# A change to a kernel

A Trainium2 kernel in raw Bass. Each change is traced through the code before it is run; then its result is given, and at the end why.

## The inputs

From the reference program:

~~~python
kernel_name = 'mk_gps_d1_gnn_r8_34b063'
~~~

The reference program's inputs, by name, type and shape:

~~~text
x: float32 [6250, 256]
src: int32 [206250]
dst: int32 [206250]
L0_gnn_W: float32 [256, 256]
L0_gnn_b: float32 [256]
L0_mix_w_qkv: float32 [1536, 256]
L0_mix_w_out: float32 [256, 512]
L0_mix_b_out: float32 [256]
L0_ffn_gate_w: float32 [256, 8]
L0_ffn_gate_b: float32 [8]
L0_ffn_w1: float32 [8, 256, 1024]
L0_ffn_b1: float32 [8, 1024]
L0_ffn_w2: float32 [8, 1024, 256]
L0_ffn_b2: float32 [8, 256]
~~~

## The kernel

This version passes the check below. Parts that the changes do not touch are left out, as marked.

~~~python
import concourse.bass as bass
import numpy as np
from concourse import mybir
from collections import namedtuple
from contextlib import ExitStack
F32 = mybir.dt.float32
F32R = mybir.dt.float32r
F16 = mybir.dt.float16
BF16 = mybir.dt.bfloat16
I32 = mybir.dt.int32
ALU = mybir.AluOpType
ACT = mybir.ActivationFunctionType
AX = mybir.AxisListType
P = 128
# ... lines 15 to 18 left out
NB = -(-N // P)
NPAD = NB * P
LAST = N - (NB - 1) * P
EP = -(-E // P)
TAIL = E - (P - 1) * EP
HT = 16
NBE = NB + NB % 2
LOW = 64
HIGH = NPAD // LOW
HS = -(-EP // HT)
NT = HS * HT
HBUF = 4
HFIRST = 11
HLEAD = 2
ROW = 125
NROW = E // ROW
SC = 15
SP_ = NROW // SC
assert ROW * NROW == E and SC * SP_ == NROW and EP >= TAIL > 0
# ... lines 38 to 47 stand in the diff
DH = 64
INNER = H * DH
IC = INNER // P
NE = 8
FF = 1024
FC = FF // P
CAP = -(-5 * N // (4 * NE))
CT = -(-CAP // P)
CROWS = CT * P
CLAST = CAP - (CT - 1) * P
CEVEN = -(-CAP // 2) * 2
HSCALE = 2048.0
TOKW = 2 * D
NQ = NB // 2
EPS = 1e-5
KV_C = 22
H_LATE = {KV_C: (21, 22, 23, *range(24, 35)), KV_C + 1: (*range(35, 40), *range(9)), NQ: (9, 10, 11, *range(40, NB))}
# ... lines 65 to 85 left out
def build(nc, x, src, dst, gnn_w, gnn_b, w_qkv, w_out, b_out, gate_w, gate_b, w1, b1, w2, b2, out):
    ctx = ExitStack()
    def sb(name, shape, dt=F32):
        return ctx.enter_context(nc.sbuf_tensor(name, shape, dt))
# ... lines 90 to 93 left out
    src_pad = dram("src_pad", (E + SLOT,), I32)
    xnT_rows = dram("xnT_rows", ((NQ + 1) * P, 4 * D), F16)
    tok_rows = dram("tok_rows", (NPAD, TOKW))
    early = ExitStack()
    def room(stack, name, shape, dt=F32):
        return stack.enter_context(nc.sbuf_tensor(name, shape, dt, side="right"))
    reg_a = room(early, "reg_a", [P, NB * D])
    reg_c = room(early, "reg_c", [P, 8800])
    reg_e = room(early, "reg_e", [P, 4416])
    reg_w = room(early, "reg_w", [P, 4096])
    early.close()
    hid_hi, hid_lo = (room(ctx, f"hid_{n}", [P, FC, CROWS], F32R) for n in ("hi", "lo"))
    w1_hi, w1_lo = (room(ctx, f"w1_{n}", [P, DC, FF], F32R) for n in ("hi", "lo"))
    w2_hi, w2_lo = (room(ctx, f"w2_{n}", [P, FC, D], F32R) for n in ("hi", "lo"))
    xT_hi, xT_lo = (room(ctx, f"xT_{n}", [P, DC, CROWS], F32R) for n in ("hi", "lo"))
    y_fine, y_nan = (room(ctx, f"y_{n}", [P, D], I32) for n in ("fine", "nan"))
    reg_b = sb("reg_b", [P, NB * D])
    reg_d = sb("reg_d", [P, 3328])
# ... lines 112 to 118 stand in the diff
    o += (RING + 1) * HIN
    assert o <= NB * D
    WN = DC * FF
    h_all = reg_b[:, :].bitcast(F16).rearrange("p (t d) -> p t d", t=NB)
    w1_raw = reg_b[:, 0:WN].rearrange("p (c f) -> p c f", c=DC)
    w2_raw = reg_b[:, WN:2 * WN].rearrange("p (f d) -> p f d", f=FC)
    GXN = CT * TOKW
    gx = [reg_b[:, 2 * WN + k * GXN:2 * WN + (k + 1) * GXN].rearrange("p (c d) -> p c d", c=CT) for k in range(2)]
    dst_rows = reg_b[:, 0:NB * ROW].rearrange("p (b j) -> p b j", b=NB)
    o = NB * ROW
    wkv_sq = reg_b[:, o:o + 1024].bitcast(BF16).rearrange("p (c e) -> p c e", c=DC)
    o += 2048
    g = o + (P + 2 * NBE) * 8
    gw_f = reg_b[:, g:g + 512].rearrange("p (c d) -> p c d", c=DC)
    gw_sq = reg_b[:, g + 512:g + 768].bitcast(BF16).rearrange("p (c d) -> p c d", c=DC)
    gw_inv = reg_b[:, g + 1024:g + 1024 + D]
    assert g + 1024 + D <= NB * D
    head_oh = reg_b[0:SP_, o:g].bitcast(F16)
    head_lo = head_oh[:, 0:P * 16].rearrange("p (t v) -> p t v", t=16)
    head_eq, head_lt = (head_oh[:, (P + k * NBE) * 16:(P + (k + 1) * NBE) * 16].rearrange("p (t v) -> p t v", t=16)
                        for k in range(2))
    src_raw = reg_c[:, 0:NT].bitcast(I32)
    lo16, hi16 = (reg_c[:, k * NT:(k + 1) * NT].bitcast(F16).rearrange("p (t w) -> p t w", w=2) for k in range(2))
# ... lines 142 to 145 left out
    for _ in range(HBUF):
        oh_lo.append(reg_c[:, o:o + LOW * HT // 2].bitcast(F16).rearrange("p (t v) -> p t v", t=HT))
        o += LOW * HT // 2
        oh_hi.append(reg_c[:, o:o + HIGH * HT // 2].bitcast(F16).rearrange("p (t v) -> p t v", t=HT))
# ... lines 150 to 153 left out
    lo_ring = [reg_c[:, k * LON:(k + 1) * LON].bitcast(F16).rearrange("p (t v) -> p t v", t=CHUNK)
               for k in range(RING + 1)]
    o = (RING + 1) * LON
    agg_lo = reg_c[:, o:o + 2 * D].rearrange("p (m d) -> p m d", m=2)
    o += 2 * D
    key_t = [reg_c[:, o + k * SLOT:o + (k + 1) * SLOT].bitcast(F16).rearrange("p (w j) -> p w j", w=2) for k in range(2)]
    o += 2 * SLOT
    x_keys = reg_c[:, o:o + SLOT].bitcast(F16).rearrange("p (w j) -> p w j", w=2)
    o += SLOT
    kT_all = [reg_c[:, o + 2 * k * SLOT:o + 2 * (k + 1) * SLOT].bitcast(F16).rearrange("p (w t u) -> p w t u", w=2, u=2)
              for k in range(3)]
    kT, x_kT = kT_all[0:2], kT_all[2]
    o += 6 * SLOT
    x_src, x_lo = (reg_c[:, o + j * SLOT:o + (j + 1) * SLOT].bitcast(I32) for j in range(2))
    o += 2 * SLOT
    key_i = reg_c[:, o:o + 2 * SLOT].bitcast(I32).rearrange("p (w j) -> p w j", w=2)
    o += 2 * SLOT
    key_off = reg_c[:, o:o + SLOT]
    o += SLOT
# ... lines 173 to 176 left out
    slot_src = reg_d[:, 0:NB * SLOT].bitcast(I32).rearrange("p (b j) -> p b j", b=NB)
    wkv_nat = reg_e[:, 0:2048].rearrange("p (c d) -> p c d", c=8)
    wkv_f = reg_e[:, 0:2048].rearrange("p (c e) -> p c e", c=DC)
    wout_nat = reg_e[:, 2048:3072].rearrange("p (c d) -> p c d", c=DC)
    b1_nat = reg_e[0:NE * FC, 3072:3200]
    kv_mean = reg_e[:, 3200:3232]
    sq = reg_e[:, 0:2048].rearrange("p (m d) -> p m d", m=2)
    k_sb = reg_e[:, 2048:3072].rearrange("p (m d) -> p m d", m=2)
    v_sb = reg_e[:, 3072:4096].rearrange("p (m d) -> p m d", m=2)
    r_sb = reg_e[:, 0:1024].rearrange("p (c d) -> p c d", c=IC)
    bd_sb = reg_e[:, 2048:2560].rearrange("p (c d) -> p c d", c=IC)
    agg_s, g_s, relu_h, mixed = (reg_e[:, k * 2 * D:(k + 1) * 2 * D].rearrange("p (m d) -> p m d", m=2)
                                  for k in range(4))
    tok_t = reg_e[:, 2048:2048 + 2 * TOKW].rearrange("p (m d) -> p m d", m=2)
    mix_f, mix_sq = relu_h, reg_e[:, 1536:1792].bitcast(BF16).rearrange("p (c d) -> p c d", c=DC)
    mix_inv = reg_e[:, 2560:2560 + D]
    xn2T = reg_e[:, 3072:3584].rearrange("p (m d) -> p m d", m=2)
# ... lines 194 to 200 stand in the diff
    utri = sb("utri", [P, P])
    utri16, ones16 = sb("utri16", [P, P], F16), sb("ones16", [P, P], F16)
    ones = sb("ones", [P, P], BF16)
    zeros16 = sb("zeros16", [1, 512], F16)
    zeros32 = sb("zeros32", [P, D])
    iota_128 = sb("iota_128", [P, P])
    iota_64 = sb("iota_64", [P, NE * CT])
    rev_8 = sb("rev_8", [P, NE])
    node_0 = sb("node_0", [P, NB])
    node_1 = sb("node_1", [P, NB])
    valid = sb("valid", [P, 1])
    eps = sb("eps", [P, 1])
    head_raw, head_i = sb("head_raw", [SP_, 16], I32), sb("head_i", [SP_, 16], I32)
    head_l16, head_h16 = sb("head_l16", [SP_, 16, 2], F16), sb("head_h16", [SP_, 16, 2], F16)
    row_f, row_i = sb("row_f", [P, NB]), sb("row_i", [P, NB], I32)
# ... lines 216 to 227 left out
    wkv_hl = reg_w[:, 0:2048].bitcast(F16).rearrange("p (l c e) -> p l c e", l=2, c=DC)
    wq, woutT = (reg_w[:, k:k + 1024].rearrange("p (c d) -> p c d", c=IC) for k in (2048, 3072))
    mix_hl = sb("mix_hl", [P, 2, DC, D], F16)
# ... lines 231 to 238 left out
    xnT_t = sb("xnT_t", [P, 2, 2, D], F16)
    x_t = sb("x_t", [P, 2, D])
    hid_full += [b_[:, :, :].rearrange("p m d -> p (m d)") for b_ in (x_t, xn_t)]
    gw_hl = x_t[:, :, :].rearrange("p m d -> p (m d)").bitcast(F16).rearrange("p (l c d) -> p l c d", l=2, c=DC)
    hist_sb = sb("hist_sb", [LOW, HIGH])
    routed = sb("routed", [P, NE], F16)
# ... lines 245 to 263 left out
    r_hot = small(NE).bitcast(F16).rearrange("p (m e) -> p m e", m=2)
    r_top, r_first, r_sum, r_prb, r_pos, r_drop, r_base, r_place, r_low, r_high = (small(2) for _ in range(10))
    r_slot, r_low_i, r_high_i = (small(2).bitcast(I32) for _ in range(3))
    bank = [ctx.enter_context(nc.psum_tensor(f"bank{k}", [P, 512], F32)) for k in range(8)]
# ... lines 268 to 278 left out
    tile_ps = [bank[k] for k in (2, 5, 6, 3)]
    key_ps = bank[4][:, 0:2 * TILES].rearrange("p (w t) -> p w t", w=2)
# ... lines 281 to 305 left out
    passed, base_set, kv_v = sem("passed"), sem("base_set"), sem("kv_v")
    key_set, key_ready, key_out, tiles_set, tile_ready, tile_out = (
        sem(n) for n in ("key_set", "key_ready", "key_out", "tiles_set", "tile_ready", "tile_out"))
    agg_done, agg_half, agg_out = sem("agg_done"), sem("agg_half"), sem("agg_out")
    x_pool, x_in_s, x_dve, x_key, x_keyT, x_keyT_out, x_tiles, x_tile, x_tile_out, x_done = (
        sem(n) for n in ("x_pool", "x_in_s", "x_dve", "x_key", "x_keyT", "x_keyT_out", "x_tiles", "x_tile",
# ... lines 312 to 315 left out
    bd_zero = sem("bd_zero")
# ... lines 317 to 341 left out
    Finish = namedtuple("Finish", "x xnT agg g relu mixed tok xn2T junk ss nr nc rn sd2 rstd bn mv log diff eq exp cum hot "
                        "top first sum prb pos drop base place low high slot low_i high_i low_hot high_val "
# ... lines 344 to 351 left out
    def place_of(n):
        first = next(places)
        for _ in range(n - 1):
            next(places)
        return reg_a[:, first:first + n]
    def one(n):
        return place_of(n).rearrange("p (m d) -> p m d", m=1)
    last_fin = Finish(
        one(D), place_of(D).bitcast(F16).rearrange("p (l m d) -> p l m d", l=2, m=1), one(D), one(D), one(D), one(D),
        one(TOKW), one(D), [place_of(D)], *(place_of(1) for _ in range(6)), [place_of(6)], one(2),
        *(one(NE) for _ in range(5)), place_of(NE // 2).bitcast(F16).rearrange("p (m e) -> p m e", m=1),
# ... lines 363 to 369 left out
    def main_phase(eng, gnn, prepare, first, second, tail):
        for b in range(3):
            gnn(b, b % 2, lambda place: prepare(b, place))
        def pairs(with_rounds):
            def pair(q):
                gnn(q * 2 + 3, 1, lambda place: first(q, place), with_rounds)
# ... lines 376 to 399 left out
    def apart(eng):
        eng.sem_inc(passed, 1)
    def rounds_of(eng, b):
        return [eng.value_load(more_at[0:1, ds(b + n, 1)], min_val=0, max_val=XMAX) for n in range(2)]
    def more_rounds(eng, rounds, work):
        if rounds:
            first, last = rounds
            with eng.If(first < last):
                with eng.Fori(first, last) as r:
                    work(r)
    def sum_part(s):
        return range((s - 1) * NB // (SLOTS - 1), s * NB // (SLOTS - 1)) if s else range(0)
    def last_block(b):
        return fixed(b, NB - 1)
    def h_tiles(q, half):
        first = sum(len(t) for p, t in H_LATE.items() if p < q)
        cut = H_TILES if q == NQ else len(H_LATE[q]) // 2
        return [(first + j, t) for j, t in enumerate(H_LATE[q]) if (j >= cut) == half]
# ... lines 418 to 439 left out
    def columns(g):
        t0, n = GROUPS[g]
        return slice(t0 * P, min((t0 + n) * P, CEVEN))
# ... lines 443 to 449 left out
    def _(sp):
# ... lines 451 to 469 left out
        sp.dma_start(src_pad[E:E + SLOT].rearrange("(p j) -> p j", p=1), src[0:SLOT].rearrange("(p j) -> p j", p=1)
# ... lines 471 to 476 left out
        def pair_rows(rows, q):
            first, n = q * (2 * P), 2 * P
            if blocks_of(q) == 1:
                n = LAST if rows is x or rows is out else P
            rows = rows[ds(first, n), :]
# ... lines 482 to 542 left out
    def _(pool):
# ... lines 544 to 547 left out
        g.iota(iota_v[:, :], pattern=[[1, P]], base=0, channel_multiplier=0,
# ... lines 549 to 582 left out
        g.iota(iota_k[:, :], pattern=[[int(KSTEP), SLOT]], base=0, channel_multiplier=0,
# ... lines 584 to 609 left out
        def starts_of(b0):
            at = slice(b0, b0 + EB)
# ... lines 612 to 616 left out
            while n > 1:
                half = n - n // 2
                chain(g.tensor_tensor(dst_rows[:, at, 0:n - half], dst_rows[:, at, 0:n - half], dst_rows[:, at, half:n],
                                      ALU.add))
                n = half
            chain(g.tensor_tensor(edge_0[:, at], row_e[:, at], dst_rows[:, at, 0], ALU.add))
# ... lines 623 to 630 left out
        chain(g.tensor_scalar(row_e[:, :], row_f[:, :], float(ROW), None, ALU.mult))
        rows_of(0)
        pool.wait_ge(base_set, 3)
# ... lines 634 to 639 left out
        def more(b, rounds):
            def work(r):
# ... lines 642 to 647 left out
                g.tensor_scalar(x_next[:, :], x_at[:, :], float(SLOT), float(E), ALU.add, ALU.min).then_inc(x_pool, 1)
# ... lines 649 to 658 left out
        def block_keys(b, k):
# ... lines 660 to 668 left out
            g.tensor_tensor(key_t[k][:, 0, :], key_t[k][:, 0, :], key_off, ALU.add).then_inc(key_set, 1)
# ... lines 670 to 694 left out
        def first(q):
# ... lines 696 to 698 left out
            g.tensor_tensor(xt, xt, b_out_bc[:, :].unsqueeze(1).to_broadcast([P, w, D]), ALU.add).then_inc(x_added, 1)
# ... lines 700 to 708 left out
            g.tensor_tensor(gs, gs, gnn_b_bc[:, :].unsqueeze(1).to_broadcast([P, w, D]), ALU.add
                            ).then_inc(fin_scaled, 2)
        def tail():
            last_rounds = rounds_of(pool, NB - 1)
            first(NQ - 1)
            more(NB - 1, last_rounds)
            first(NQ)
        pool.wait_ge(b_in, 48)
        main_phase(pool, gnn, lambda b, s: None, lambda q, s: first(q), lambda q, s: None, tail)
# ... lines 718 to 737 left out
        def expert(e, k, more):
# ... lines 739 to 759 left out
            for group, (t0, n) in enumerate(GROUPS):
# ... lines 761 to 766 left out
                def add_rows():
                    for c in range(t0, t0 + n):
                        pool.wait_ge(y_fixed, e * CT + c + 1)
                        apart(pool)
                        nc.gpsimd.tensor_tensor(y_out[c % NY], y_out[c % NY], gx[k][:, c, D:2 * D], ALU.add
# ... lines 772 to 785 left out
    def _(act):
        a = nc.scalar
        act.sem_inc(tile_out, len(tile_ps))
# ... lines 789 to 792 left out
        a.activation(hi16, hi_i.unsqueeze(2).to_broadcast([P, NT, 2]), ACT.Copy).then_inc(hi16_set, 1)
        def weights_out(n):
            act.wait_ge(wT_ready, max(n + 1, 4))
            ps = wT_ps[n]
            if n < 4:
                ins = a.activation(wkv_f[:, :, 2 * n * P:(2 * n + 2) * P].rearrange("p c (m e) -> p m c e", m=2),
                                   ps[:, :].rearrange("p (m c e) -> p m c e", m=2, c=DC), ACT.Copy)
            elif n < 6:
                ins = a.activation(woutT[:, :, (n - 4) * P:(n - 3) * P], ps[:, :].rearrange("p (c d) -> p c d", c=IC),
                                   ACT.Copy)
            else:
                ins = a.activation(b1_cols[:, :], ps[:, 0:NE * FC], ACT.Copy)
# ... lines 805 to 807 left out
        def ln_means(q):
            for m in range(blocks_of(q)):
                ins = a.activation(ln_junk[m], node_rows(q * 2 + m), ACT.Copy, scale=-1.0 / D, accum_out=ln_nm[:, m:m + 1])
# ... lines 811 to 830 left out
        def high_T(q):
# ... lines 832 to 834 left out
            a.activation(xnT_t[:, 0, 0:w, :], kvT_ps[:, 0:w * D].rearrange("p (m d) -> p m d", m=w), ACT.Copy,
                         scale=HSCALE).then_inc(kvT_out, 1)
        def kv_squares(q, m):
# ... lines 838 to 842 left out
            a.activation(k_sb[:, m, :], kv_ps[m][0][:, :], ACT.Copy, scale=HSCALE ** -2).then_inc(k_out, 1)
            act.wait_ge(hw_ready, q * 2 + m + 1)
            apart(act)
            a.activation(node_rows(q * 2 + m), hw_ps, ACT.Copy).then_inc(hw_out, 1)
        def kv_roots(q, m):
            act.wait_ge(kv_dve, q * 2 + m + 1)
            at = slice(m * 2 * H, (m + 1) * 2 * H)
# ... lines 850 to 852 left out
        def twice(ps):
            return ps.unsqueeze(3).to_broadcast([P, 2, TILES, 2])
        def key_evac(b, k):
            act.wait_ge(key_ready, b + 1)
            a.activation(kT[k], twice(key_ps), ACT.Copy).then_inc(key_out, 1)
# ... lines 858 to 882 left out
        def h_high(q, half):
            for _, t in h_tiles(q, half):
                act.wait_ge(hw_out, t + 1)
                a.activation(h_all[:, t, 0:D], xn_all[:, t, :], ACT.Copy, scale=deg_rs[:, t:t + 1]).then_inc(h_hi, 1)
# ... lines 887 to 894 left out
        def early_steps():
# ... lines 896 to 904 left out
            a.activation(gw_sq, gw_f, ACT.Square).then_inc(wkv_prep, 1)
            ln_rows(0)
            high_T(0)
            ln_means(1)
            ln_vars(1)
            act.wait_ge(wkv_prep, WKV["norm_set"])
            a.activation(kv_sd[:, 0:2 * H], kv_max, ACT.Sqrt)
            a.activation(norm_bc[:, :], norm_bc[:, :], ACT.Sqrt).then_inc(wkv_prep, 1)
            for n in range(4, 7):
                weights_out(n)
            act.wait_ge(wkv_prep, WKV["unit_set"])
            a.activation(wkv_hl[:, 0], wkv_f, ACT.Copy, scale=HSCALE)
            a.activation(gw_hl[:, 0], gw_f, ACT.Copy, scale=HSCALE).then_inc(wkv_prep, 1)
            for g in range(1, 4):
                act.wait_ge(x_in[g], 16)
        kv_phase(act, early_steps, kv_pair, late_pair)
# ... lines 921 to 928 stand in the diff
            apart(act)
            a.activation(agg_lo[:, k, :], agg_ps[k][:, D:2 * D], ACT.Copy, scale=rin[:, ds(b, 1)]).then_inc(agg_half, 1)
        def more(b, k, rounds):
            def work(r):
                act.wait_ge(x_keyT, r + 1)
                apart(act)
                a.activation(x_kT, twice(key_ps), ACT.Copy).then_inc(x_keyT_out, 1)
                for s in range(SLOTS):
                    act.wait_ge(x_tile, r * SLOTS + s + 1)
                    apart(act)
                    tile_evac(k, s, 0).then_inc(x_tile_out, 1)
            more_rounds(act, rounds, work)
        def gnn(b, k, fin, with_rounds=True):
            if fixed(b, 1):
                act.wait_ge(h_pool, len(H_POOL))
                act.wait_ge(more_out, 1)
# ... lines 945 to 947 left out
            for s in range(SLOTS):
                act.wait_ge(tile_ready, b * SLOTS + s + 1)
                apart(act)
                tile_evac(k, s, s % len(tile_ps)).then_inc(tile_out, 1)
# ... lines 952 to 957 left out
        def prepare(b, s):
            if (b, s) == (0, 9):
                act.wait_ge(mix_prep, MIX["r_ready"])
                for m in range(2):
                    ins = a.activation(r_sb[:, 2 * m:2 * m + 2, :].rearrange("p c d -> p (c d)"), r_ps[m][:, :],
                                       ACT.Copy, scale=1.0 / N)
                ins.then_inc(mix_prep, 1)
            if (b, s) == (1, 3):
                act.wait_ge(mix_prep, MIX["m_ready"])
                a.activation(mix_f.rearrange("p c d -> p (c d)"), m_ps[:, :], ACT.Copy).then_inc(mix_prep, 1)
# ... lines 968 to 970 left out
            if (b, s) == (2, 8):
                act.wait_ge(mix_prep, MIX["mix_unit"])
                a.activation(mix_hl[:, 0], mix_f, ACT.Copy, scale=HSCALE).then_inc(mix_prep, 1)
        def first(q, s):
# ... lines 975 to 986 left out
        def second(q, s):
# ... lines 988 to 991 left out
            if s == 11:
                act.wait_ge(fin_xn2T, q + 1)
                a.activation(o.xn2T[:, 0:w, :], o.tp_ps[:, 0:w * D].rearrange("p (m d) -> p m d", m=w), ACT.Copy
# ... lines 995 to 998 left out
        def tail():
            last_rounds = rounds_of(act, NB - 1)
            half_out(NB - 2, 1)
            for s in (8, 9, 11):
                first(NQ - 1, s)
# ... lines 1004 to 1007 left out
            for s in (8, 9, 11):
                first(NQ, s)
# ... lines 1010 to 1013 left out
        main_phase(act, gnn, prepare, first, second, tail)
        def high_w1(e):
            act.wait_ge(w1_in, (e + 1) * 16)
            a.activation(w1_hi[:, :, :], w1_raw, ACT.Copy).then_inc(w1_hi_set, 1)
        def high_w2(e):
            act.wait_ge(w2_in, (e + 1) * 16)
            a.activation(w2_hi[:, :, :], w2_raw, ACT.Copy).then_inc(w2_hi_set, 1)
        def high_rows(e, ps):
            for p in ps:
                act.wait_ge(xT_ready, e * XG2 + p + 1)
                a.activation(xT_hi[:, :, p * 2 * P:(p + 1) * 2 * P],
                             bank[XB + p % 2][:, :].rearrange("p (c n) -> p c n", c=DC), ACT.Copy).then_inc(xT_hi_set, 1)
# ... lines 1026 to 1032 left out
        def expert(e, k, more):
            count = filled(e, act)
            def hidden(g):
                at = columns(g)
                w = at.stop - at.start
                for f in range(FC):
# ... lines 1039 to 1045 left out
                    a.activation(hid_hi[:, f, at], hid_full[f % NH][:, 0:w], ACT.Copy).then_inc(hid_hi_set, 1)
            def scale(g):
                for c in range(GROUPS[g][0], sum(GROUPS[g])):
# ... lines 1049 to 1052 left out
                    a.activation(y_sb[c % 2][0:w, :], y_sum[c % 2][0:w, :], ACT.Copy, scale=slot_prb[0:w, ds(t, 1)]
# ... lines 1054 to 1068 left out
    def _(pe):
        t_ = nc.tensor
        def transpose2(out_ps, rows):
            for c in range(DC):
                ins = t_.transpose(out_ps[:, c * P:(c + 1) * P], rows[:, c * P:(c + 1) * P], ident[:, :])
# ... lines 1074 to 1077 left out
        def weights(n):
# ... lines 1079 to 1086 left out
            elif n < 6:
                for c in range(IC):
                    ins = t_.transpose(ps[:, c * P:(c + 1) * P], wout_nat[:, n - 4, c * P:(c + 1) * P], ident[:, :])
            else:
                ins = t_.transpose(ps[:, 0:NE * FC], b1_nat, ident[0:NE * FC, 0:NE * FC])
            ins.then_inc(wT_ready, 1)
        def hist(s, k, last=False):
            pe.wait_ge(hot_ready, s + 1)
            for t in range(HT):
                ins = t_.matmul(hist_ps, oh_lo[k][:, t, :], oh_hi[k][:, t, :], start=False,
                                stop=last and t == HT - 1)
            ins.then_inc(hist_done if last else hot_used, 1)
        def column_norms():
# ... lines 1100 to 1102 left out
            for h in range(2):
                for c in range(DC):
                    t_.matmul(wkv_n2[h][:, :], ones[:, :], wkv_sq[:, c, h * INNER:(h + 1) * INNER], start=(c == 0),
                              stop=(c == DC - 1))
            for c in range(DC):
                ins = t_.matmul(gw_n2, ones[:, :], gw_sq[:, c, :], start=(c == 0), stop=(c == DC - 1))
            ins.then_inc(wkv_prep, 1)
        def early_steps():
            pe.wait_ge(consts, 3)
            t_.matmul(hist_ps, zeros16[:, 0:LOW], zeros16[:, 0:HIGH], start=True, stop=False)
# ... lines 1113 to 1117 left out
            for t in range(16):
                t_.matmul(head_ps, head_lo[:, t, :], head_eq[:, t, 0:NB], start=(t == 0), stop=False)
            for t in range(16):
                ins = t_.matmul(head_ps, ones16[0:SP_, :], head_lt[:, t, 0:NB], start=False, stop=(t == 15))
            ins.then_inc(head_cnt, 1)
            for s in range(HFIRST):
# ... lines 1124 to 1132 left out
                if s == 8:
                    pe.wait_ge(wkv_prep, WKV["norm_set"])
                    t_.matmul(dots_ps[:, :], zeros16[:, 0:P], zeros16[:, 0:512], start=True, stop=False
# ... lines 1136 to 1147 left out
        def thirds(out_ps, m, right, left=xnT_t):
            for n, (lx, lw) in enumerate(HALVES):
                for c in range(DC):
                    ins = t_.matmul(out_ps, left[:, lx, m, c * P:(c + 1) * P], right(lw, c), start=(n + c == 0),
# ... lines 1152 to 1161 left out
        def kv_sums(q, m):
            pe.wait_ge(k_out, q * 2 + m + 1)
            pe.wait_ge(v_out, q * 2 + m + 1)
            for c in range(IC):
                ins = t_.matmul(dots_ps[:, c * P:(c + 1) * P], v_sb[:, m, c * P:(c + 1) * P],
# ... lines 1167 to 1182 left out
        def degrees():
            pe.wait_ge(hist_out, 1)
            for half, move in enumerate((ident[0:LOW, :], up_64)):
                ins = t_.matmul(deg_ps, move, hist_sb[:, half:HIGH:2], start=(half == 0), stop=(half == 1))
            ins.then_inc(deg_ready, 1)
            pe.wait_ge(edge_set, NB // EB)
            t_.matmul(end_ps, next_row, edge_0[:, 0:NB], start=True, stop=False)
            t_.matmul(end_ps, next_col, edge_0[:, 1:NB + 1], start=False, stop=True).then_inc(end_ready, 1)
        def keys_T(lo, hi):
            for w, of in enumerate((lo, hi)):
                for half in range(2):
                    ins = t_.matmul(key_ps[half * 64:half * 64 + 64, w, :], of, ident16[:, half * 64:half * 64 + 64],
# ... lines 1195 to 1199 left out
        def late_pair(q):
            def beside(k):
                if (q, k) == (KV_C, 0):
                    for s in range(HS - HLEAD, HS):
                        hist(s, s % HBUF, s == HS - 1)
                if (q, k) == (KV_C, 1):
                    degrees()
                if (q, k) == (NQ - 1, 0):
                    block_keys(0, 0)
                if (q, k) == (NQ - 1, 1):
                    pe.wait_ge(degin_set, 1)
                    t_.transpose(degT_ps, deg_in[:, :], ident[:, :]).then_inc(degT_ready, 1)
                if (q, k) == (NQ, 3):
                    pe.wait_ge(more_set, 1)
                    t_.matmul(more_ps, more_r[:, :], utri[0:NB, 0:NB], start=True, stop=True).then_inc(more_ready, 1)
            kv_pair(q, beside)
        kv_phase(pe, early_steps, hist_pair, late_pair)
        pe.wait_ge(w_in2, 16)
        def prepare(b, s):
            if (b, s) == (0, 2):
                pe.wait_ge(mix_prep, MIX["bd_set"])
            if (b, s) == (0, 5):
                pe.wait_ge(more_out, 1)
                for c in range(IC):
                    ins = t_.matmul(r_ps[c // 2][:, c % 2 * D:(c % 2 + 1) * D], bd_sb[:, c, :], woutT[:, c, :],
                                    start=True, stop=True)
                ins.then_inc(mix_prep, 1)
            if (b, s) == (0, 12):
                pe.wait_ge(mix_prep, MIX["r_out"])
                for d in range(DC):
                    for c in range(IC):
                        ins = t_.matmul(m_ps[:, d * D:(d + 1) * D], wq[:, c, d * P:(d + 1) * P], r_sb[:, c, :],
                                        start=(c == 0), stop=(c == IC - 1))
                ins.then_inc(mix_prep, 1)
            if (b, s) == (1, 10):
                pe.wait_ge(mix_prep, MIX["mix_sq_set"])
# ... lines 1236 to 1246 stand in the diff
            return ins
        def more(b, k, rounds):
            def work(r):
                pe.wait_ge(x_key, r + 1)
                pe.wait_ge(key_out, NB if fixed(b, NB - 1) or fixed(b, NB - 2) else b + 3)
                apart(pe)
                keys_T(x_keys[:, 0, :], x_keys[:, 1, :]).then_inc(x_keyT, 1)
                pe.wait_ge(tile_out, NB * SLOTS + len(tile_ps) if fixed(b, NB - 1) else b * SLOTS + (2 * SLOTS + len(tile_ps)))
                for s in range(SLOTS):
                    if s % CG == 0:
                        pe.wait_ge(x_tiles, r * CHUNKS + (s // CG + 1))
# ... lines 1258 to 1264 stand in the diff
            more_rounds(pe, rounds, work)
            t_.matmul(agg_ps[k][:, 0:2], zeros16[:, 0:P], zeros16[:, 0:2], start=False, stop=True).then_inc(agg_done, 1)
        def gnn(b, k, fin, with_rounds=True):
# ... lines 1268 to 1276 stand in the diff
                    block_keys(b + 1, 1 - k)
                if not fixed(b, 0) and sum_part(s):
                    if s == 1:
                        pe.wait_ge(tile_out, b * SLOTS + len(tile_ps))
                        apart(pe)
                        pe.wait_ge(agg_out, b)
                        apart(pe)
                        if fixed(b, 1):
                            pe.wait_ge(h_lo, N_LATE)
                            pe.wait_ge(h_pool, len(H_POOL))
                    sum_up(1 - k, sum_part(s), True)
                fin(s)
            if not fixed(b, 0):
                more(b - 1, 1 - k, rounds_of(pe, b - 1) if with_rounds else None)
        def first(q, s):
# ... lines 1292 to 1305 left out
        def second(q, s):
# ... lines 1307 to 1314 left out
            if s == 13:
                pe.wait_ge(fin_xn2T_out, q + 1)
                for m in range(w):
                    for c in range(DC):
                        ins = t_.matmul(o.gate_ps[:, m, :], o.xn2T[:, m, c * P:(c + 1) * P], gate_w_sb[:, c, :],
                                        start=(c == 0), stop=(c == DC - 1))
                ins.then_inc(fin_gate, 1)
        def count(q):
            w, o = blocks_of(q), fin_of(q)
            pe.wait_ge(route_hot, q + 1)
            for m in range(w):
                t_.matmul(o.cum_ps[:, m, :], utri16[:, :], o.hot[:, m, :], start=True, stop=False)
                if m:
                    t_.matmul(o.cum_ps[:, m, :], ones16[:, :], o.hot[:, 0, :], start=False, stop=False)
                ins = t_.matmul(o.cum_ps[:, m, :], ones16[:, :], routed[:, :], start=False, stop=True)
            ins.then_inc(route_cum, 1)
        def place(q):
            w, o = blocks_of(q), fin_of(q)
            pe.wait_ge(slot_hot, q + 1)
            for m in range(w):
                ins = t_.matmul(inv_ps, o.low_hot[m], o.high_val[m], start=(m == 0), stop=(m == w - 1))
            ins.then_inc(slot_used, 1)
        def tail():
            last_rounds = rounds_of(pe, NB - 1)
            for s in (5, 6):
                first(NQ - 1, s)
            pe.wait_ge(tile_out, NB * SLOTS + len(tile_ps))
            pe.wait_ge(agg_out, NB)
            sum_up(0, range(NB // 2), True)
            first(NQ - 1, 14)
            sum_up(0, range(NB // 2, NB))
            more(NB - 1, 0, last_rounds)
            first(NQ, 6)
            for s in (10, 13):
                second(NQ - 1, s)
            first(NQ, 5)
            for s in (10, 13):
                second(NQ, s)
            first(NQ, 14)
# ... lines 1354 to 1356 left out
            t_.matmul(total_ps, ones16[:, :], routed[:, :], start=True, stop=True).then_inc(route_cum, 1)
        main_phase(pe, gnn, prepare, first, second, tail)
        def rows_T(e, k, ps):
            for p in ps:
# ... lines 1361 to 1366 left out
                for i in range(2):
                    for c in range(DC):
                        ins = t_.transpose(bank[XB + p % 2][:, c * 2 * P + i * P:c * 2 * P + (i + 1) * P],
                                           gx[k][:, 2 * p + i, c * P:(c + 1) * P], ident[:, :])
                ins.then_inc(xT_ready, 1)
        def expert(e, k, more):
            pe.wait_ge(w1_lo_set, e + 1)
            count = filled(e, pe)
            def up(g):
# ... lines 1376 to 1378 left out
                for f in range(FC):
                    fs = slice(f * P, (f + 1) * P)
                    pe.wait_ge(hid_full_set, e * UPS + g * FC + f + 1)
                    for c in range(DC):
                        t_.matmul(bank[f % 4][:, 0:w], w1_hi[:, c, fs], xT_hi[:, c, at], start=(c == 0), stop=False)
                        t_.matmul(bank[f % 4][:, 0:w], w1_hi[:, c, fs], xT_lo[:, c, at], start=False, stop=False)
                        ins = t_.matmul(bank[f % 4][:, 0:w], w1_lo[:, c, fs], xT_hi[:, c, at], start=False,
                                        stop=(c == DC - 1))
                    ins.then_inc(up_ready, 1)
            def down(g):
                if g:
                    pe.wait_ge(hid_lo_set, e * UPS + (g + 1) * FC + NH)
                for c in range(GROUPS[g][0], sum(GROUPS[g])):
                    w = min(P, CAP - c * P)
                    at = slice(c * P, c * P + w)
                    pe.wait_ge(y_read, e * CT + c + 1)
                    y_ps = bank[4 + c % 2][0:w, 0:D]
                    for f in range(FC):
                        if g + c == 0:
                            pe.wait_ge(hid_lo_set, e * UPS + f + 1 + NH)
                        t_.matmul(y_ps, hid_hi[:, f, at], w2_hi[:, f, :], start=(f == 0), stop=False)
                        t_.matmul(y_ps, hid_hi[:, f, at], w2_lo[:, f, :], start=False, stop=False)
                        ins = t_.matmul(y_ps, hid_lo[:, f, at], w2_hi[:, f, :], start=False, stop=(f == FC - 1))
# ... lines 1402 to 1412 left out
    def _(dve):
        v_ = nc.vector
# ... lines 1415 to 1420 left out
        v_.memset(routed[:, :], 0.0).then_inc(base_set, 1)
        v_.memset(inv_acc[:, :], 0.0).then_inc(inv_added, 1)
        v_.memset(more_at[:, :], 0).then_inc(base_set, 1)
        v_.memset(edge_0[:, NB:NB + 1], float(E)).then_inc(base_set, 1)
# ... lines 1425 to 1431 left out
        def marks(out, iota, keys, op):
            rows, tiles, n = out.shape
            shape = [rows, tiles, n // 2, 2]
            return v_.tensor_tensor(out.rearrange("p t (v u) -> p t v u", u=2),
                                    iota.rearrange("p (v u) -> p v u", u=2).unsqueeze(1).to_broadcast(shape),
                                    keys.unsqueeze(2).to_broadcast(shape), op)
        marks(head_lo, iota_v[0:SP_, 0:P], head_l16[:, :, :], ALU.is_gt)
        marks(head_eq, iota_v[0:SP_, 0:NBE], head_h16[:, :, :], ALU.is_equal)
        marks(head_lt, iota_v[0:SP_, 0:NBE], head_h16[:, :, :], ALU.is_gt).then_inc(head_set, 1)
# ... lines 1441 to 1445 left out
        def hot(s, k):
            dve.wait_ge(hot_used, s + 1)
            marks(oh_lo[k], iota_v[:, 0:LOW], lo16[:, ds(s * HT, HT), :], ALU.is_equal)
            marks(oh_hi[k], iota_v[:, 0:HIGH], hi16[:, ds(s * HT, HT), :], ALU.is_equal).then_inc(hot_ready, 1)
        def early_steps():
            groups = wkv_f.rearrange("p c (h d) -> p (c h) d", d=DH)
            wkv_heads = wkv_f.rearrange("p c (h d) -> p c h d", d=DH)
            for s in range(HFIRST + HLEAD):
                hot(s, s % HBUF)
                if s == 1:
                    dve.wait_ge(head_cnt, 1)
                    link(v_.tensor_scalar(row_f[:, :], head_ps, -1.0, 0.0, ALU.add, ALU.max))
                    v_.tensor_copy(row_i[:, :], row_f[:, :]).then_inc(row_set, 1)
                if s == 1:
                    dve.wait_ge(wT_out, 4)
                    link(v_.tensor_reduce(out=kv_mean, in_=groups, op=ALU.add, axis=AX.X))
# ... lines 1462 to 1502 left out
        def variances(q, m):
            at = slice(m * 2 * H, (m + 1) * 2 * H)
            dve.wait_ge(kv_sq, q * 2 + m + 1)
            v_.tensor_reduce(out=kv_var[:, at], in_=sq[:, m, :].rearrange("p (g d) -> p g d", d=DH), op=ALU.add,
                             axis=AX.X).then_inc(kv_v, 1)
            dve.wait_ge(kv_v, (q * 2 + m) * 3 + 1)
            v_.tensor_tensor(kv_var[:, at], kv_var[:, at], kv_eps, ALU.add).then_inc(kv_dve, 1)
        def scaled_v(q, m):
            at = slice(m * 2 * H, (m + 1) * 2 * H)
# ... lines 1512 to 1519 left out
            v_.tensor_tensor(v_sb[:, m, :].rearrange("p (h d) -> p h d", d=DH),
                             kv_ps[m][1][:, :].rearrange("p (h d) -> p h d", d=DH),
                             sc.unsqueeze(2).to_broadcast([P, H, DH]), ALU.mult).then_inc(v_out, 1)
        def kv_pair(q, beside):
            if not fixed(q, NQ):
                ln_scale(q + 1)
            variances(q, 0)
            beside(0)
            scaled_v(q, 0)
            beside(1)
            if not fixed(q, NQ):
                variances(q, 1)
                low_T(q + 1)
                beside(2)
                scaled_v(q, 1)
# ... lines 1535 to 1544 stand in the diff
            dve.wait_ge(degin_set, 1)
            v_.tensor_scalar(rin[:, :], deg_in[:, :], 1.0, None, ALU.max).then_inc(degin_set, 1)
            v_.tensor_scalar(deg_k[:, :], deg_in[:, :], KSTEP, -KSTEP / 2, ALU.mult, ALU.add).then_inc(degin_set, 1)
        def key_halves(b):
            apart(dve)
            src_b = slot_src[:, ds(b, 1), :].rearrange("p a j -> p (a j)")
            v_.tensor_scalar(key_i[:, 0, :], src_b, P - 1, None, ALU.bitwise_and)
            v_.tensor_scalar(key_i[:, 1, :], src_b, 7, None, ALU.logical_shift_right).then_inc(key_int, 1)
        def rounds():
            dve.wait_ge(degT_ready, 1)
            link(v_.tensor_reduce(out=most[:, :], in_=degT_ps, op=ALU.max, axis=AX.X))
            link(v_.tensor_scalar(most_i[:, :], most[:, :], float(SLOT - 1), None, ALU.add))
            link(v_.tensor_scalar(most_i[:, :], most_i[:, :], SLOT.bit_length() - 1, None, ALU.logical_shift_right))
            v_.tensor_scalar(more_r[:, :], most_i[:, :], -1.0, 0.0, ALU.add, ALU.max).then_inc(more_set, 1)
        def degrees(k):
# ... lines 1560 to 1567 stand in the diff
                v_.tensor_scalar(deg[:, :], deg_ps, 1.0, None, ALU.max).then_inc(deg_set, 1)
                block_ends()
            if k == 3:
                dve.wait_ge(deg_rt, 1)
                v_.reciprocal(deg_rs[:, :], deg_sd[:, :]).then_inc(deg_ok, 1)
                keys_begin()
        def keys_begin():
            dve.wait_ge(in_rt, 1)
# ... lines 1576 to 1588 stand in the diff
                    degrees(k)
                if q == NQ - 1 and k == 1:
                    h_low(q, 0)
                if q == NQ:
                    if k == 0:
                        dve.wait_ge(key_out, 1)
                    chunk(0, k, k).then_inc(tiles_set, 1)
            kv_pair(q, beside)
            if q == KV_C:
                h_low(q, 0)
                dve.wait_ge(key_set, 1)
                key_halves(1)
            if q < NQ:
                h_low(q, 1)
            if q == NQ - 1:
                rounds()
# ... lines 1605 to 1611 left out
        def h_low(q, half):
            for n, t in h_tiles(q, half):
# ... lines 1614 to 1616 left out
        def mix_input():
# ... lines 1618 to 1620 left out
            for half in range(2):
                r = slice(half * DH, (half + 1) * DH)
# ... lines 1623 to 1627 left out
        def agg_evac(b, k):
# ... lines 1629 to 1633 left out
            v_.scalar_tensor_tensor(agg[:, k, :], agg_ps[k][:, 0:D], rin[:, ds(b, 1)], agg_lo[:, k, :],
                                    ALU.mult, ALU.add).then_inc(agg_out, 1)
        def more(b, rounds):
            def work(r):
                dve.wait_ge(x_in_s, r * 16 + 16)
                left = deg_k[:, ds(b, 1)]
                m = [0]
                def step(ins):
                    m[0] += 1
                    ins.then_inc(x_dve, 1)
                    dve.wait_ge(x_dve, r * 4 + m[0])
                apart(dve)
                step(v_.tensor_scalar(left, left, -KSTEP * SLOT, -KSTEP / 2, ALU.add, ALU.max))
                step(v_.tensor_scalar(x_lo[:, :], x_src[:, :], P - 1, None, ALU.bitwise_and))
                apart(dve)
                step(v_.scalar_tensor_tensor(x_keys[:, 0, :], iota_k[:, :], left, x_lo[:, :], ALU.subtract, ALU.max))
                step(v_.tensor_scalar(x_lo[:, :], x_src[:, :], 7, None, ALU.logical_shift_right))
                v_.tensor_copy(x_keys[:, 1, :], x_lo[:, :]).then_inc(x_key, 1)
                dve.wait_ge(x_keyT_out, r + 1)
                for c in range(CHUNKS):
                    if c:
# ... lines 1655 to 1661 stand in the diff
                if c == 0:
                    if not fixed(b, 0):
                        dve.wait_ge(tile_ready, b * SLOTS)
                    chunk(k, CHUNKS - 1, RING - 1).then_inc(tiles_set, 1)
                elif not fixed(b, NB - 1):
                    if c == 1:
                        dve.wait_ge(key_out, b + 2)
                    dve.wait_ge(tile_ready, b * SLOTS + c * CG)
                    chunk(1 - k, c - 1, c - 1).then_inc(tiles_set, 1)
                if c == 0 and not fixed(b, 0) and not fixed(b, 1):
                    agg_evac(b - 2, k)
                if c == 1 and not fixed(b, NB - 1) and not fixed(b, NB - 2):
                    dve.wait_ge(key_set, b + 2)
                    key_halves(b + 2)
                fin(c)
            if not fixed(b, 0):
# ... lines 1678 to 1703 left out
        def first(q, c):
# ... lines 1705 to 1712 left out
            if c == 3:
# ... lines 1714 to 1719 left out
                step(v_.tensor_tensor(o.mixed[:, 0:w, :], o.mixed[:, 0:w, :], o.x[:, 0:w, :], ALU.add), q)
# ... lines 1721 to 1726 left out
                for m in range(w):
                    ins = v_.scalar_tensor_tensor(o.tok[:, m, D:2 * D], o.relu[:, m, :], o.rn[:, m:m + 1],
                                                  o.mixed[:, m, :], ALU.mult, ALU.add)
# ... lines 1730 to 1737 left out
        def second(q, c):
# ... lines 1739 to 1747 left out
            if c == 3:
                dve.wait_ge(fin_gate, q + 1)
                logits, diff, eq, hot_ = (b_[:, 0:w, :] for b_ in (o.log, o.diff, o.eq, o.hot))
                top, low_first = o.top[:, 0:w], o.first[:, 0:w]
                step(v_.tensor_tensor(logits, o.gate_ps[:, 0:w, :], gate_b_bc[:, :].unsqueeze(1).to_broadcast([P, w, NE]),
                                      ALU.add), q)
# ... lines 1754 to 1756 left out
                step(v_.tensor_scalar(eq, diff, 0.0, None, ALU.is_equal), q)
# ... lines 1758 to 1760 left out
                ins = v_.tensor_tensor(hot_, rev, low_first.unsqueeze(2).to_broadcast([P, w, NE]), ALU.is_equal)
# ... lines 1762 to 1766 left out
        def add_slots(p):
            dve.wait_ge(inv_added, p + 1)
            dve.wait_ge(slot_used, p + 2)
            v_.tensor_tensor(inv_acc[:, :], inv_acc[:, :], inv_ps, ALU.add).then_inc(inv_added, 1)
        def route(p, q):
            w, o = blocks_of(p), fin_of(p)
            top, low_first, sums, prb, pos, drop, base, place, low, high, slot, low_i, high_i = (b_[:, 0:w] for b_ in (
                o.top, o.first, o.sum, o.prb, o.pos, o.drop, o.base, o.place, o.low, o.high, o.slot, o.low_i, o.high_i))
            hot_, mine = o.hot[:, 0:w, :], o.cum[:, 0:w, :]
            dve.wait_ge(route_exp, p + 1)
            step(v_.tensor_reduce(out=sums, in_=o.exp[:, 0:w, :], op=ALU.add, axis=AX.X), q)
# ... lines 1778 to 1783 left out
            for m in range(w):
                step(v_.tensor_tensor(routed[:, :], routed[:, :], hot_[:, m, :], ALU.add), q)
            step(v_.tensor_reduce(out=pos, in_=mine, op=ALU.add, axis=AX.X), q)
            v_.tensor_scalar(base, low_first, -float(CROWS), float(NE * CROWS - 1), ALU.mult, ALU.add)
            step(v_.tensor_scalar(drop, pos, float(CAP), float(2 * NE * CROWS), ALU.is_gt, ALU.mult), q)
            step(v_.tensor_tensor(place, base, pos, ALU.add), q)
            step(v_.tensor_tensor(slot, place, drop, ALU.add), q)
# ... lines 1791 to 1795 left out
            for m in range(w):
                node = node_1[:, ds(p * 2 + m, 1)]
                v_.tensor_scalar(o.low_hot[m], iota_128[:, :], low[:, m:m + 1], None, ALU.is_equal)
                v_.tensor_scalar(o.high_val[m][:, 0:NE * CT], iota_64[:, :], high[:, m:m + 1], node, ALU.is_equal, ALU.mult)
                ins = v_.tensor_scalar(o.high_val[m][:, NE * CT:2 * NE * CT], iota_64[:, :], high[:, m:m + 1],
                                       prb[:, m:m + 1], ALU.is_equal, ALU.mult)
            ins.then_inc(slot_hot, 1)
        def tail():
            last_rounds = rounds_of(dve, NB - 1)
            agg_evac(NB - 2, 1)
            first(NQ - 1, 1)
            first(NQ - 1, 3)
# ... lines 1808 to 1811 left out
            first(NQ, 3)
# ... lines 1813 to 1818 left out
        main_phase(dve, gnn, prepare, first, second, tail)
# ... lines 1820 to 1827 left out
        chain(v_.tensor_scalar(inv_m[:, :], in_slot, 0.0, float(2 * N), ALU.is_equal, ALU.mult))
        chain(v_.tensor_scalar(inv_f[:, :], in_slot, -1.0, None, ALU.add))
        dve.wait_ge(route_cum, NQ + 2)
        chain(v_.tensor_copy(tokens[:, :], total_ps[0:1, :]))
        v_.tensor_tensor(inv_i[:, :], inv_f[:, :], inv_m[:, :], ALU.add).then_inc(inv_set, 1)
        for k in range(NY):
            chain(v_.memset(y_out[k], 0.0))
        def low_rows(e, ps):
            for p in ps:
                at = slice(p * 2 * P, (p + 1) * 2 * P)
# ... lines 1838 to 1845 left out
        def expert(e, k, more):
            count = filled(e, dve)
            def low_hidden(g):
                at = columns(g)
                for f in range(FC):
# ... lines 1851 to 1853 left out
                    if g == 0 and f in (1, 3):
                        half = slice((f // 2) * (FC // 2), (f // 2 + 1) * (FC // 2))
                        dve.wait_ge(w2_hi_set, e + 1)
                        v_.tensor_tensor(w2_lo[:, half, :], w2_raw[:, half, :], w2_hi[:, half, :].bitcast(F32),
                                         ALU.subtract).then_inc(w2_lo_set, 1)
            def fix(c):
# ... lines 1860 to 1872 left out
                v_.tensor_scalar(fine, y, 0.0, 0.0, ALU.mult, ALU.is_equal)
# ... lines 1874 to 1882 left out
            def rows(g):
                t0, n = GROUPS[g]
                for c in range(t0, t0 + n + 1):
                    if c < t0 + n:
# ... lines 1887 to 1889 left out
                        v_.tensor_tensor(y_sum[c % 2][0:w, :], bank[4 + c % 2][0:w, 0:D], b2_all[k][0:w, :], ALU.add
# ... lines 1891 to 1905 left out
def kernel(**inputs):
# ... lines 1907 to 1916 left out
    build(nc, *args)
    r = _run(nc, [arrays], core_ids=[0])
    return r.results[0]["out_0"]
~~~

## The check

Each version is built for the chip and then run in the instruction-level simulator with its race detector on. The run must end, and the outputs must be finite and agree with the reference within bounds. A version can fail by a data race, a semaphore race, a deadlock, NaN or inf, wrong values, a read of memory that it has not written, or a refusal by the build. The simulator fills memory that was never written with NaN and refuses most reads of bytes that still belong to an earlier tile. The race detector takes semaphore waits and drains, with what follows from them, as order. Queue order serves between TensorE's matmuls and transposes, except in the row-tile case below; on another engine it does not order a compute instruction's write after an earlier compute instruction's read, whatever the distance. It also counts as data races, when nothing orders them, two engines on one PSUM bank and 32-partition quadrant, reads included; two matmuls from different row tiles of one tiling mode into one bank and quadrant; and two Pool instructions in which different Q7 cores both read or both write the same 16 partitions, the cores being counted from each operand's start partition. A wait on an engine's compute instruction covers its earlier compute instructions. Most reads of SBUF or PSUM bytes last written under another tensor's name are refused, padding included.

## Change 1, to the kernel above

~~~diff
--- before.py
+++ after.py
@@ -38,10 +38,10 @@
 SLOT = 64
 TILES = P // 2
 CHUNK = 16
-CG = CHUNK // 4
 CHUNKS = TILES // CHUNK
-GROUP = 4
-SLOTS = TILES // GROUP
+GROUP = 8
+SLOTS = P // GROUP
+CG = SLOTS // CHUNKS
 RING = 4
 XMAX = E // SLOT + 1
 H = 8
@@ -112,7 +112,7 @@
     xn_all = reg_a[:, 0:NB * D].rearrange("p (t d) -> p t d", t=NB)
     ATN = NB * P // 2
     AT = [reg_a[:, k * ATN:(k + 1) * ATN].bitcast(F16).rearrange("p (h d) -> p h d", h=NB) for k in range(2)]
-    HIN, LON = CHUNK * 2 * NB // 2, CHUNK * P // 2
+    HIN, LON = CHUNK * NBE // 2, CHUNK * P // 2
     o = 2 * ATN
     hi_ring = [reg_a[:, o + k * HIN:o + (k + 1) * HIN].bitcast(F16).rearrange("p (t v) -> p t v", t=CHUNK)
                for k in range(RING + 1)]
@@ -194,7 +194,6 @@
     sq_junk = [reg_e[:, 3584 + k * D:3584 + (k + 1) * D] for k in range(2)]
     tiny = reg_e[:, 4096:4416]
     iota_v = sb("iota_v", [P, P], F16)
-    iota_h = sb("iota_h", [P, 2 * NB], F16)
     iota_k = sb("iota_k", [P, SLOT])
     ident = sb("ident", [P, P])
     ident16 = sb("ident16", [P, P], F16)
@@ -921,8 +920,9 @@
         act.wait_ge(h_lo, N_TILES)
         act.wait_ge(h_pool, 1)
         def tile_evac(k, s, bk):
-            return a.activation(AT[k].rearrange("p h (w t) -> p h w t", w=2)[:, :, :, s * GROUP:(s + 1) * GROUP],
-                                tile_ps[bk][:, 0:GROUP * 2 * NB].rearrange("p (t w h) -> p h w t", w=2, t=GROUP), ACT.Copy)
+            first = s % 2 * TILES + s // 2 * GROUP
+            return a.activation(AT[k][:, :, first:first + GROUP],
+                                tile_ps[bk][:, 0:GROUP * NB].rearrange("p (t h) -> p h t", t=GROUP), ACT.Copy)
         def half_out(b, k):
             act.wait_ge(agg_out, b + 1)
             act.wait_ge(agg_done, b + 1)
@@ -1236,11 +1236,11 @@
                 for c in range(DC):
                     ins = t_.matmul(mix_n2, ones[:, :], mix_sq[:, c, :], start=(c == 0), stop=(c == DC - 1))
                 ins.then_inc(mix_prep, 1)
-        def build(c, s, bk):
-            for i in range(GROUP):
-                ins = t_.matmul(tile_ps[bk][:, i * 2 * NB:(i + 1) * 2 * NB], lo_ring[c][:, s % CG * GROUP + i, :],
-                                hi_ring[c][:, s % CG * GROUP + i, :], start=True, stop=True)
-            return ins
+        def build(c, s, bk, i):
+            half = slice(s % 2 * SLOT, (s % 2 + 1) * SLOT)
+            t = s % CG // 2 * GROUP + i
+            return t_.matmul(tile_ps[bk][:, i * NB:(i + 1) * NB], lo_ring[c][half, t, :], hi_ring[c][half, t, 0:NB],
+                             start=True, stop=True)
         def sum_up(k, parts, first=False):
             for h in parts:
                 ins = t_.matmul(agg_ps[k][:, :], AT[k][:, h, :], h_all[:, h, :], start=(first and h == 0), stop=False)
@@ -1258,7 +1258,9 @@
                     if s:
                         pe.wait_ge(x_tile_out, r * SLOTS + s)
                     apart(pe)
-                    build(RING, s, 0).then_inc(x_tile, 1)
+                    for i in range(GROUP):
+                        ins = build(RING, s, 0, i)
+                    ins.then_inc(x_tile, 1)
                 pe.wait_ge(x_tile_out, r * SLOTS + SLOTS)
                 apart(pe)
                 sum_up(k, range(NB)).then_inc(x_done, 1)
@@ -1268,9 +1270,14 @@
             for s in range(SLOTS):
                 if s % CG == 0:
                     pe.wait_ge(tiles_set, b * CHUNKS + (s // CG + 1))
-                pe.wait_ge(tile_out, b * SLOTS + (s + 1))
-                apart(pe)
-                build(s // CG, s, s % len(tile_ps)).then_inc(tile_ready, 1)
+                if s % 2 == 0:
+                    pe.wait_ge(tile_out, b * SLOTS + (s + 2))
+                    apart(pe)
+                    for i in range(GROUP):
+                        for w in range(2):
+                            ins = build(s // CG, s + w, (s + w) % len(tile_ps), i)
+                            if i == GROUP - 1:
+                                ins.then_inc(tile_ready, 1)
                 if s == 2 and not last_block(b):
                     if k == 0:
                         fin(-1)
@@ -1535,10 +1542,6 @@
                 beside(3)
         def hist_pair(q):
             kv_pair(q, lambda k: hot(q * HBUF + (HFIRST + HLEAD + k), (HFIRST + HLEAD + k) % HBUF))
-        def block_iota():
-            v_.tensor_copy(iota_h[0:64, :], iota_v[0:64, 0:2 * NB])
-            v_.tensor_scalar(iota_h[64:P, :], iota_v[64:P, 0:2 * NB], -float(NB), None, ALU.add
-                             ).then_inc(base_set, 1)
         def block_ends():
             dve.wait_ge(end_ready, 1)
             v_.tensor_tensor(deg_in[:, :], end_ps, edge_0[:, 0:NB], ALU.subtract).then_inc(degin_set, 1)
@@ -1560,8 +1563,6 @@
             if k == 0:
                 dve.wait_ge(hist_done, 1)
                 v_.tensor_copy(hist_sb[:, :], hist_ps).then_inc(hist_out, 1)
-            if k == 1:
-                block_iota()
             if k == 2:
                 dve.wait_ge(deg_ready, 1)
                 dve.wait_ge(end_ready, 1)
@@ -1576,13 +1577,13 @@
             v_.reciprocal(rin[:, :], in_sd[:, :]).then_inc(rin_set, 1)
             dve.wait_ge(slots_in, 16 * NB)
             key_halves(0)
-            dve.wait_ge(base_set, 4)
+            dve.wait_ge(base_set, 3)
             dve.wait_ge(consts, 19)
             dve.wait_ge(deg_ok, 1)
         def chunk(k, c, ring):
             g0 = c * CHUNK
             marks(lo_ring[ring], iota_v[:, :], kT[k][:, 0, g0:g0 + CHUNK, :], ALU.is_equal)
-            return marks(hi_ring[ring], iota_h[:, :], kT[k][:, 1, g0:g0 + CHUNK, :], ALU.is_equal)
+            return marks(hi_ring[ring], iota_v[:, 0:NBE], kT[k][:, 1, g0:g0 + CHUNK, :], ALU.is_equal)
         def late_pair(q):
             def beside(k):
                 if q == KV_C:
@@ -1655,7 +1656,7 @@
                         dve.wait_ge(x_tile, r * SLOTS + c * CG)
                     g0 = c * CHUNK
                     marks(lo_ring[RING], iota_v[:, :], x_kT[:, 0, g0:g0 + CHUNK, :], ALU.is_equal)
-                    marks(hi_ring[RING], iota_h[:, :], x_kT[:, 1, g0:g0 + CHUNK, :], ALU.is_equal).then_inc(x_tiles, 1)
+                    marks(hi_ring[RING], iota_v[:, 0:NBE], x_kT[:, 1, g0:g0 + CHUNK, :], ALU.is_equal).then_inc(x_tiles, 1)
             more_rounds(dve, rounds, work)
         def gnn(b, k, fin, with_rounds=True):
             for c in range(CHUNKS):
~~~

### Trace

1. Hunks in order.
- Constants: `GROUP` 4→8, `SLOTS = P // GROUP`, `CG = SLOTS // CHUNKS`.
- `HIN` halves to `CHUNK * NBE // 2`, which alters the strides of `hi_ring` in `reg_a`.
- Buffer `iota_h` is dropped.
- `tile_evac`: new `AT[k]` columns and a new PSUM view.
- `build` takes `i` and uses 64-partition operands into `tile_ps` (banks 2, 5, 6, 3).
- `more` on PE: the loop over `i` moves out of `build`; `x_tile`.
- `gnn` on PE: slots s and s+1 are interleaved; `tile_out`, `tile_ready`.
- `block_iota` and its call go; the `base_set` wait goes 4→3.
- `chunk` and DVE `more` compare with `iota_v[:, 0:NBE]`.

2. Counts. Do the slot and chunk numbers still agree with every unchanged wait? `TILES`=64, so `CHUNKS`=4. Old `SLOTS`=64/4=16; new `SLOTS`=128/8=16. Old `CG`=16/4=4; new `CG`=16/4=4. Every `b * SLOTS`, `r * SLOTS` and `c * CG` keeps its value, as do `sum_part` and the stage numbers passed to `fin`.

3. Which node does a matmul serve? `keys_T` puts each half's keys on partitions `half * 64:half * 64 + 64`, with the 64 nodes of that half along the free axis. Partition 64·half+j, column t thus holds slot j of node 64·half+t. `build` takes `half = s % 2` and `t = s % CG // 2 * GROUP + i` in ring `s // CG`.
- s=0: half 0, t=0..7.
- s=1: half 1, t=0..7.
- s=6: ring 1, half 0, local t=8..15, global 24..31.
- s=15: ring 3, half 1, local 8..15, global 56..63.

`first = s % 2 * TILES + s // 2 * GROUP` gives 0, 64, 24 and 64+56=120. These match, and the 16 slots cover columns 0..127 once each.

4. Same values as before? Formerly one K=128 product made both halves, kept apart by shifting the iota by `NB` on partitions 64 and up. Now each half is contracted alone over its 64 partitions, so the unshifted iota is right on both. The hi key is `src >> 7`, below `NB`, and `iota_v` holds 0..127. Empty slots are excluded by the lo key, whose code is unaltered. Values agree.

5. Shapes. `marks` splits the last axis into pairs, so it needs an even width: `NBE = NB + NB % 2` is even. A ring is 16·`NBE` F16 elements, which is 8·`NBE` words, exactly `HIN`. The rhs slice `0:NB` skips any padding column. The evacuation reads `0:GROUP * NB`, the former 8·`NB` columns, as `p h t`, and writes `[P, NB, 8]`. Both sides agree, and the width within a bank is as before.

6. Operand rules. lhsT and rhs both start at partition 0 or both at 64, and the output starts at partition 0. The Trainium skill's TensorE page permits row tiles at 0/32/64/96 when the position matches the operands' start partitions. Each product has `start=True, stop=True`. Its bit clear over the bank harms nothing, because nothing in these banks accumulates across the eight products.

7. Row tiles in one bank: can s and s+1 meet? In `gnn` the bank is `tile_ps[(s + w) % 4]`: even slots, row tile 0, use banks 2 and 6; odd slots, row tile 64, use banks 5 and 3. For s=0 the stream is bank 2, bank 5, bank 2, bank 5 and so on. The Trainium skill's PSUM page makes two row tiles in one bank a collision, and here each bank sees one row tile only. Modulus 4 is even, so this holds for every block.

8. In `more` every slot uses bank 2, with alternating row tiles. PE: `if s: pe.wait_ge(x_tile_out, r * SLOTS + s)`. ACT increments `x_tile_out` only after `act.wait_ge(x_tile, r * SLOTS + s + 1)`, and that comes from the last matmul of slot s. So slot 1 (row tile 64) follows slot 0's completion through ACT. Slot 0 of a later round, and the next block's s=0, follow `pe.wait_ge(x_tile_out, r * SLOTS + SLOTS)`. Before the first round, the `tile_out` wait covers block b+1's evacuations, and through `tile_ready` its matmuls. Ordered by semaphores throughout.

9. PSUM reuse in `gnn`. `tile_out` starts at 4. At s=0 the wait is 2 and at s=2 it is 4, both already met in block 0. At s=4 it is 6, meaning evacuations 0 and 1 are done, exactly the banks rewritten. At s=14 it is 16, meaning evacuations 0..11, and slots 14 and 15 reuse the banks of 10 and 11. `s + 2` is therefore the count for the later of the pair.

10. Can `tile_ready` be met too early, now that consecutive increments come from different row tiles? Issue order at i=7 is w=0 then w=1, each incrementing. ACT slot s waits `s + 1` and reads slot s's bank. Slot s+1's increment arriving first would be the danger. The TensorE page states that concurrent matmuls start and end in program order even across tiles, and a wait on an engine's compute instruction covers its earlier compute instructions. DVE's ring rewrite waits `b * SLOTS + c * CG`, a multiple of 4, so both members of the pair have counted. A detector that treated the two row tiles' increments as unordered would object here; the stated rule speaks against it.

11. Deadlock? PE at even s needs evacuation s-3, one further than before. ACT at (0, 9) awaits `r_ready`, produced by PE at s=5, whose builds needed evacuations 0 and 1. ACT's s=11 step uses PE's s=10 work, whose builds needed evacuations up to 7. At s=2 PE waits `b * SLOTS + 4`, only the previous block, so `block_keys` does not depend on this block's evacuations. PE needs `tiles_set` only at s%4=0, as before. Some ACT waits in 952–957 and 975–991 are left out; the printed ones form no cycle.

12. Removed block. `block_iota` was the fourth `base_set` increment; three remain printed (`routed`, `more_at`, `edge_0`), and DVE now waits 3. Pool's `base_set` wait was already 3. `iota_v` is written by Pool over all partitions, and DVE already reads it in `marks(head_lo, …)` and `hot`, ahead of `chunk` in its stream. No printed line still names `iota_h`.

13. Moved ring bytes in `reg_a`. The rings begin at `2 * ATN` as before and end earlier, so they are a subset of the old span. That base is word `NB * 128`, the middle of `xn_all`. With `NB` about 49 (`NQ` is a separate `H_LATE` key above `KV_C + 1`), the rings touch tiles 24 to about 32. `H_LATE[KV_C]` converts `range(24, 35)`, long before `chunk` at `q == NQ`. ACT's `h_high` readers precede DVE's `h_low` of the same tiles, whose waits are left out. The old rings covered these tiles too. How `places` is set is in lines 344–351, left out; a shorter ring cannot grow into it.

14. Weighing. Mapping, counts, bank reuse and buffer extents all close. The riskiest new access is the odd slots' row-tile-64 write beside the even slots' row tile 0. It is closed by `(s + w) % len(tile_ps)` keeping parities on separate banks, and in `more` by the `x_tile_out` wait. The residual doubt is how the checker views `tile_ready` across row tiles. The forecast is a pass.

Verdict before the run: it passes the check (chance of passing: 82 in 100).

### Result

The version failed with a data race.

~~~text
PsumBankConflict: PSUM bank conflict (core 0): DVE READ(bank3) and the earlier Activation READ(bank3) both use PSUM bank 3, partitions 0-31, and nothing orders them: the earlier instruction is Activation instruction #504 and engine DVE is only synchronized with Activation instructions through #490.
Prior Instruction I-3069 : ACT Activation out=[dt.float16@reg_a_set+72:[[25088, 128], [128, 49], [1, 8]]] in=[dt.float32@bank3_set:[[512, 128], [1, 49], [49, 8]], 0, 1, 0] func=ActivationFunctionType.Copy  update:S[tile_out]++1
Current Instruction I-17144 : DVE TensorCopy wait:S[bd_zero]>=1 out=[dt.float32@reg_e_set+2048:[[4416, 64], [128, 4], [1, 64]]] in=[dt.float32@bank3_set:[[512, 64], [128, 4], [1, 64]]] 
~~~

## Trying a fix

The earlier read is slot 3's evacuation in block 0: bank3 is `tile_ps[3]`, and `reg_a_set+72` matches `first` = 64 + 8. The current DVE copy, waiting on `bd_zero`, reads 64-column blocks of bank3 into `reg_e_set+2048`, which is `bd_sb`; it is likely in `mix_input`. DVE is synchronized with Activation only through #490, not #504. PE's guard is the `bd_set` wait in `prepare` at (0, 2). Formerly slot 3 was built after it; the pairing now issues slots 2 and 3 before `fin(2)`. The initial `tile_out` count of 4 protects nothing here. A repair can place `bd_set` before the pair; `fin(1)` is the last callback before it. The other printed PE prepare steps guard no tile bank used by this pairing.

~~~diff
--- before.py
+++ after.py
@@ -1217,5 +1217,5 @@
         pe.wait_ge(w_in2, 16)
         def prepare(b, s):
-            if (b, s) == (0, 2):
+            if (b, s) == (0, 1):
                 pe.wait_ge(mix_prep, MIX["bd_set"])
             if (b, s) == (0, 5):
~~~

With `bd_set` awaited in `fin(1)`, DVE's bank3 reads precede both slot 3's matmuls and its evacuation. The risk is a deadlock, since `block_keys(1, 1)` now follows the wait. Before change 1, DVE's c=1 wait for four `tile_ready` counts already required `bd_set` first, so `mix_input` must run by `fin(0)`, before the `key_out` wait. The left-out producer of `bd_zero` and a fault hidden in later row-tile ordering leave moderate doubt. Chance of passing: 85 in 100.

The patched version passed the check.

The pass confirms that awaiting `bd_set` in `fin(1)` orders the bank 3 accesses and, in this run, brings no deadlock; the patched version was not run on a chip. It cures the fault and keeps the pairing, but slot 2's builds and `block_keys(1, 1)` can no longer overlap DVE's copy. A wait just before the s=2 pair would serve too. That `MIX["bd_set"]` counts the DVE copy out of bank 3 rests on left-out lines; the pass, with only this wait moved, bears it out. That the other PE prepare steps guard no tile bank is a guess: the banks of `r_ps`, `m_ps` and `mix_n2` are not printed.

## Why change 1 failed

The check's rule decides: two engines on one PSUM bank and quadrant conflict, reads included. The Trainium skill's PSUM page agrees: such ScalarE and VectorE reads raise `PSUM_COLLISION` when they overlap. Before the change, `fin(2)` ran between the builds of slots 2 and 3 and kept PE out of bank 3. Slot 3 may also overwrite the sums DVE still needs, so a chip could be harmed (not run).

The trace in hindsight. Step 9 went wrong. It noted that at s=2 the wait "is 4, both already met in block 0" and treated earlier evacuations as the only prior users of the four banks. It did not ask who used bank 3 before block 0, or what had kept the first slot-3 build back.

Step 11 came to the s=2 trip but checked only `block_keys` and deadlock. No step asked which builds now run ahead of a `fin(s)` that they used to follow.

The printed code showed the guard that the patched version moves. `prepare` waits for `bd_set` at `(0, 2)`, yet PE first reads `bd_sb` at `(0, 5)`. A wait three slots early, just before the first build into bank 3, points to a guard on that bank.

Step 14 then repeated the error of step 9 by counting bank reuse among the things that "all close", and ranked the row-tile pairing as the riskiest access. The message names no row-tile fault, and the patched version passed with that pairing in place. The counts and column arithmetic of steps 2 and 3 hold.

To carry over. When a loop is changed to issue two trips' work at once, check each wait that stood between those trips, including waits inside per-trip callbacks, and ask what the second trip's first write overwrites when its slot semaphore starts with free credits.
